# A change to a kernel

A Trainium2 kernel in raw Bass. Each change is traced through the code before it is run; then its result is given, and at the end why.

## The inputs

From the reference program:

~~~python
kernel_name = 'mk_seq_postln_d1_jaxref_r8_f17f9a'
_drawn_inputs = setup_inputs
def setup_inputs(seed: int=0):
    np.random.seed(seed)
    _w = jnp.asarray
    def _L0_attn_setup():
        import jax, jax.numpy as jnp
        import numpy as np
        H, KV, HD, HID = (32, 8, 128, 512)
        THETA, FACTOR, HI_FF, LO_FF, ORIG_MAX = (500000.0, 8.0, 4.0, 1.0, 1024)
        def _llama3_inv_freq():
            inv = 1.0 / THETA ** (np.arange(0, HD, 2, dtype=np.float64) / HD)
            wavelen = 2.0 * np.pi / inv
            low_wl = ORIG_MAX / LO_FF
            high_wl = ORIG_MAX / HI_FF
            smooth = (ORIG_MAX / wavelen - LO_FF) / (HI_FF - LO_FF)
            scaled = np.where(wavelen > low_wl, inv / FACTOR, inv)
            mid = (wavelen <= low_wl) & (wavelen >= high_wl)
            scaled = np.where(mid, (1 - smooth) * inv / FACTOR + smooth * inv, scaled)
            return scaled.astype(np.float32)
        def _rope_cos_sin(T):
            inv = _llama3_inv_freq()
            pos = np.arange(T, dtype=np.float32)
            freqs = pos[:, None] * inv[None, :]
            emb = np.concatenate([freqs, freqs], axis=-1)
            return (jnp.asarray(np.cos(emb)), jnp.asarray(np.sin(emb)))
        def _rotate_half(x):
            x1, x2 = jnp.split(x, 2, axis=-1)
            return jnp.concatenate([-x2, x1], axis=-1)
        key = jax.random.key(seed)
        ks = jax.random.split(key, 5)
        s = 1.0 / np.sqrt(HID)
        return {'x': jax.random.normal(ks[0], (1, 256, HID), jnp.float32), 'wq': jax.random.normal(ks[1], (HID, H * HD), jnp.float32) * s, 'wk': jax.random.normal(ks[2], (HID, KV * HD), jnp.float32) * s, 'wv': jax.random.normal(ks[3], (HID, KV * HD), jnp.float32) * s, 'wo': jax.random.normal(ks[4], (H * HD, HID), jnp.float32) * s}
    _L0_attn_in = _L0_attn_setup()
    def _L0_ffn_setup():
        import jax, jax.numpy as jnp
        import numpy as np
        RMS_EPS = 1e-05
        key = jax.random.key(seed)
        k1, k2, k3, k4 = jax.random.split(key, 4)
        B, S, H, I = (1, 256, 512, 1792)
        x = jax.random.normal(k1, (B, S, H), dtype=jnp.float32)
        ln_w = jnp.ones((H,), dtype=jnp.float32)
        gate_w = jax.random.normal(k2, (I, H), dtype=jnp.float32) * 0.02
        up_w = jax.random.normal(k3, (I, H), dtype=jnp.float32) * 0.02
        down_w = jax.random.normal(k4, (H, I), dtype=jnp.float32) * 0.02
        return {'x': x, 'ln_w': ln_w, 'gate_w': gate_w, 'up_w': up_w, 'down_w': down_w}
    _L0_ffn_in = _L0_ffn_setup()
    _d = {'L0_attn_x': _L0_attn_in['x'], 'L0_attn_wq': _L0_attn_in['wq'], 'L0_attn_wk': _L0_attn_in['wk'], 'L0_attn_wv': _L0_attn_in['wv'], 'L0_attn_wo': _L0_attn_in['wo'], 'L0_ffn_ln_w': _L0_ffn_in['ln_w'], 'L0_ffn_gate_w': _L0_ffn_in['gate_w'], 'L0_ffn_up_w': _L0_ffn_in['up_w'], 'L0_ffn_down_w': _L0_ffn_in['down_w']}
    _x0 = _d['L0_attn_x']
    _d['L0_attn_x'] = jax.random.normal(jax.random.fold_in(jax.random.key(seed), 1), (1, 1024, 512), dtype=_x0.dtype)
    del _x0
    return _d
def setup_inputs(seed=0):
    import zlib
    import numpy as np
    out = dict(_drawn_inputs(seed))
    spreads = {'L0_ffn_ln_w': (1.0, 0.2)}
    factors = {}
    for name, (base, spread) in spreads.items():
        noise = np.random.default_rng([zlib.crc32(name.encode()), seed]).standard_normal(out[name].shape)
        drawn = base * np.exp(spread * noise) if base else spread * noise
        out[name] = jnp.asarray(drawn.astype(out[name].dtype))
    for name, factor in factors.items():
        out[name] = (out[name] * factor).astype(out[name].dtype)
    return out
~~~

## The kernel

This version passes the check below. Parts that the changes do not touch are left out, as marked.

~~~python
from contextlib import ExitStack
import concourse.bass as bass
from concourse import mybir
F32 = mybir.dt.float32
F32R = mybir.dt.float32r
BF16 = mybir.dt.bfloat16
ALU = mybir.AluOpType
ACT = mybir.ActivationFunctionType
AX = mybir.AxisListType
P = 128
HEADS, KV_HEADS, HD = 32, 8, 128
T, HID, INTER = 1024, 512, 1792
REP = HEADS // KV_HEADS
NT = T // P
NC = HID // P
HALF = T // 2
HT = NT // 2
GROUPS = KV_HEADS
PAIRS = INTER // (2 * P)
LN_EPS = 1e-5
RMS_EPS = 1e-5
MASKED = -3.0e38
class Tally:
# ... lines 24 to 32 stand in the diff
    }
    def __init__(self):
        self.n = dict.fromkeys(self.PER, 0)
        self.marks = {}
# ... lines 37 to 41 left out
    def mark(self, name, kind):
        self.marks[name] = (kind, self.n[kind])
    def marked(self, name):
        return self.at(*self.marks[name])
    def add(self, kind, count=1):
        self.n[kind] += count
    def enter(self, group):
        self.group = group
    def leave(self, iterations):
        self.group = 0
        for kind, per in self.PER.items():
# ... lines 53 to 76 stand in the diff
    width = P * (i + 1)
    if width <= 512:
        return [(0, 0, width)]
    return [(0, 0, width // 2), (512, width // 2, width // 2)]
def layer_kernel(nc, x, wq, wk, wv, wo, ln_w, gate_w, up_w, down_w, cos_t, sin_t, out):
# ... lines 82 to 88 left out
    with ExitStack() as ctx:
        def sb(name, shape, dt=F32):
            return ctx.enter_context(nc.sbuf_tensor(name, [P] + shape, dt))
        def sem(name):
            return ctx.enter_context(nc.semaphore(name))
        y = sb("y", [NT, HID])
        xT_hi, xT_lo = sb("xT_hi", [NC, T], F32R), sb("xT_lo", [NC, T], F32R)
        PT_hi, PT_lo = sb("PT_hi", [12, HALF], F32R), sb("PT_lo", [12, HALF], F32R)
        Q_hi, Q_lo = sb("Q_hi", [2, T], F32R), sb("Q_lo", [2, T], F32R)
        K_hi, K_lo = sb("K_hi", [2, T], F32R), sb("K_lo", [2, T], F32R)
        V_hi, V_lo = sb("V_hi", [NT, HD], F32R), sb("V_lo", [NT, HD], F32R)
        O_hi, O_lo = sb("O_hi", [T], F32R), sb("O_lo", [T], F32R)
        V_stage = sb("V_stage", [T])
        cos_sb, sin_sb = sb("cos_sb", [T]), sb("sin_sb", [T])
        wq_raw, wq_hi, wq_lo = sb("wq_raw", [NC, HD]), sb("wq_hi", [NC, HD], F32R), sb("wq_lo", [NC, HD], F32R)
# ... lines 104 to 110 stand in the diff
        neg_max = sb("neg_max", [4])
        row_sum, row_rcp = sb("row_sum", [2, NT]), sb("row_rcp", [2, NT])
        ln_w_sb = sb("ln_w_sb", [NC])
# ... lines 114 to 116 left out
        eps_ln, eps_rms = sb("eps_ln", [1]), sb("eps_rms", [1])
        def part(tensor, at, shape):
# ... lines 119 to 121 left out
        gT = [part(t, 0, (NC, 2 * P)) for t in (PT_hi, PT_lo)]
        uT = [part(t, NC * 2 * P, (NC, 2 * P)) for t in (PT_hi, PT_lo)]
# ... lines 124 to 130 stand in the diff
        ACC = ctx.enter_context(nc.psum_tensor("ACC", [P, 2, HALF], F32))
        xbank = [[S[:, c // 2, (c % 2) * HALF:(c % 2 + 1) * HALF] for c in range(NC)],
                 [TP[:, 0], TP[:, 1], ACC[:, 0], ACC[:, 1]]]
        def pt_views(dst, i, u, bank):
            blocks = min(4, i + 1 - 4 * u)
# ... lines 136 to 142 stand in the diff
        w_hi_done = sem("w_hi_done")
        wq_done, wkv_done, wo_done = sem("wq_done"), sem("wkv_done"), sem("wo_done")
        xt_done, xt_hi_done, xt_lo_done = sem("xt_done"), sem("xt_hi_done"), sem("xt_lo_done")
        score_done = sem("score_done")
        max_done = sem("max_done")
        exp_done = sem("exp_done")
# ... lines 149 to 157 stand in the diff
        rcp_done = sem("rcp_done")
        stats_done = sem("stats_done")
        var_done = sem("var_done")
        std_done = sem("std_done")
        inv_done = sem("inv_done")
        ln_done = sem("ln_done")
        sq_done = sem("sq_done")
        nx_done = sem("nx_done")
# ... lines 166 to 170 left out
        out_ready, out_done = sem("out_ready"), sem("out_done")
        eps_done = sem("eps_done")
        block = ctx.enter_context(nc.Block())
        @block.sync
        def _(sp):
            for half in range(2):
                rows = slice(half * HT, (half + 1) * HT)
                sp.dma_start(y[:, rows, :], x_v[:, rows, :]).then_inc(x_in[half], 16)
# ... lines 179 to 186 stand in the diff
                sp.dma_start(ln_w_sb[:], ln_w_v).then_inc(ln_w_in, 16)
            sp.dma_start(wo_raw[:], wo[0:HD, :]).then_inc(wo_in, 16)
            sp.dma_start(gate_raw[:], gate_w[0:2 * P, :].rearrange("(a p) k -> p a k", p=P)).then_inc(gate_in, 16)
            sp.dma_start(up_raw[:], up_w[0:2 * P, :].rearrange("(a p) k -> p a k", p=P)).then_inc(up_in, 16)
            def load_wq(h):
                sp.wait_ge(wq_done, h)
                sp.dma_start(wq_raw[:], wq_v[:, :, bass.ds(h * HD, HD)]).then_inc(wq_in, 16)
# ... lines 194 to 232 left out
        def _(pool):
# ... lines 234 to 244 left out
            def split(kind, raw, hi, lo, arrived, done):
# ... lines 246 to 248 left out
                nc.gpsimd.tensor_tensor(lo, raw, hi.bitcast(F32), ALU.subtract).then_inc(done, 1)
# ... lines 250 to 254 left out
            def split_wkv():
                split("wkv", flat(wkv_raw), flat(wkv_hi), flat(wkv_lo), wkv_in, wkv_done)
# ... lines 257 to 310 stand in the diff
            with pool.Fori(0, GROUPS - 1) as g:
                n.enter(g)
                k_slot = pool.snap((g + 1) % 2)
# ... lines 314 to 328 left out
        def _(act_e):
            n = Tally()
            def exponent(j, i):
# ... lines 332 to 335 left out
                if width > 512:
                    src = S[:, slot].rearrange("p (a b) -> p a b", a=2)[:, :, 0:width // 2]
                    dst = dst.rearrange("p (a b) -> p a b", a=2)
# ... lines 339 to 341 left out
            def tp_high(i):
                for u in range(tp_banks(i)):
                    act_e.wait_ge(tp_done, n["pt"] + 1)
# ... lines 345 to 379 stand in the diff
                    nc.scalar.activation(xT_hi[:, c, half * HALF:(half + 1) * HALF], banks[c], ACT.Copy,
# ... lines 381 to 389 stand in the diff
            with act_e.Fori(0, GROUPS - 1) as g:
                n.enter(g)
                k_slot = act_e.snap((g + 1) % 2)
                for j, i in LOOP_STEPS:
                    step(j, i, k_slot)
# ... lines 395 to 401 stand in the diff
                act_e.wait_ge(var_done, (half + 1) * HT)
                cols = slice(half * HT, (half + 1) * HT)
                deviation(cols, mean_var[:, cols, 1], eps_ln, 1.0)
            def rms_deviation(half):
                for t in range(half * HT, (half + 1) * HT):
                    act_e.wait_ge(ln_done, t + 1)
                    if t >= 2:
                        act_e.wait_ge(sq_done, t - 1)
# ... lines 410 to 422 left out
            def activation(p, u):
                half, i2 = divmod(u, 2)
                act_e.wait_ge(gu_done, p * 4 + (u + 1))
                nc.scalar.activation(rope_c[:, u % 2], S[:, u % 2, 0:HALF], ACT.Silu).then_inc(silu_done, 1)
                act_e.wait_ge(prod_done, p * 4 + (u + 1))
                nc.scalar.activation(act[0][:, i2, half * HALF:(half + 1) * HALF], rope_s[:, u % 2], ACT.Copy).then_inc(act_hi_done, 1)
            def pair(p, last=False):
                for u in range(4):
                    activation(p, u)
                    if u in (1, 2):
# ... lines 433 to 439 stand in the diff
            rms_deviation(0)
            gate_up_high(2, tp_base)
# ... lines 442 to 460 left out
        def _(dve):
# ... lines 462 to 474 left out
            def tp_low(i):
                for u in range(tp_banks(i)):
                    dve.wait_ge(tp_hi_done, n["pt"] + 1)
                    hi, src = pt_views(PT_hi, i, u, n.n["pt"] % 2)
# ... lines 479 to 542 stand in the diff
            with dve.Fori(0, GROUPS - 1) as g:
                n.enter(g)
# ... lines 545 to 559 left out
            def product(p, u, first=False):
                dve.wait_ge(silu_done, p * 4 + (u + 1))
                if u >= 2 or not first:
                    dve.wait_ge(act_lo_done, p * 4 + (u - 1))
# ... lines 564 to 571 stand in the diff
                    if u in (1, 2):
                        down_low(u - 1, p * 6 + (tp_base + 4))
                for t in range(NT):
                    down_add(p, t)
# ... lines 576 to 582 stand in the diff
                nc.vector.bn_aggr(mean_var[:, t, :], stats[:, t, :]).then_inc(var_done, 1)
            def inverses(turn, cols):
                dve.wait_ge(std_done, turn)
                nc.vector.reciprocal(inv_spread[:, cols], spread[:, cols]).then_inc(inv_done, 1)
# ... lines 587 to 592 left out
            def xT_low(half):
                for c in range(NC):
                    dve.wait_ge(xt_hi_done, (2 + half) * NC + c + 1)
                    cols = slice(half * HALF, (half + 1) * HALF)
                    nc.vector.scalar_tensor_tensor(out=xT_lo[:, c, cols], in0=xbank[half][c], scalar=ln_w_sb[:, c:c + 1],
                                                   in1=xT_hi[:, c, cols].bitcast(F32), op0=ALU.mult,
                                                   op1=ALU.subtract).then_inc(xt_lo_done, 1)
# ... lines 600 to 624 stand in the diff
            inverses(4, cols[1])
            for t in tiles[1]:
# ... lines 627 to 643 left out
            def finish(t):
                inverses(5 + t, slice(t, t + 1))
# ... lines 646 to 652 stand in the diff
        @block.tensor
        def _(pe):
            n = Tally()
            def product(dst, a, b, start, stop):
                nc.tensor.matmul(dst, a[0], b[0], start=start, stop=False)
                nc.tensor.matmul(dst, a[0], b[1], start=False, stop=False)
                return nc.tensor.matmul(dst, a[1], b[0], start=False, stop=stop)
# ... lines 660 to 677 left out
            def transposes(i, tile):
                pe.wait_ge(exp_done, n.at("tile", tile + 1))
                for u in range(tp_banks(i)):
                    bank = n.n["pt"] % 2
                    if n.n["pt"] >= 2:
                        pe.wait_ge(tp_lo_done, n["pt"] - 1)
                    for b in range(4 * u, min(4 * u + 4, i + 1)):
                        last = nc.tensor.transpose(TP[:, bank, (b % 4) * P:(b % 4 + 1) * P],
                                                   probs[:, tile % 2, b * P:(b + 1) * P], ident[:])
# ... lines 687 to 753 stand in the diff
                        last = nc.tensor.transpose(banks[c][:, t * P:(t + 1) * P],
                                                   src(half * HT + t)[:, c * P:(c + 1) * P], ident[:])
                    last.then_inc(xt_done, 1)
            pe.wait_ge(const_done, 7)
            for half in range(2):
# ... lines 759 to 768 stand in the diff
            with pe.Fori(0, GROUPS - 1) as g:
                n.enter(g)
# ... lines 771 to 792 left out
            def gate_up(p, u, first=False):
# ... lines 794 to 796 left out
                cols, rows = slice(half * HALF, (half + 1) * HALF), slice(i2 * P, (i2 + 1) * P)
                for bank, w in enumerate((gT, uT)):
                    for c in range(NC):
                        last = product(S[:, u % 2, bank * HALF:(bank + 1) * HALF], [a[:, c, rows] for a in w],
                                       [a[:, c, cols] for a in (xT_hi, xT_lo)], c == 0, c == NC - 1)
                last.then_inc(gu_done, 1)
# ... lines 803 to 814 stand in the diff
                    down(p, t)
                    if t < 4 and not last:
                        gate_up_transposes(p + 1, t, p * 6 + (tp_base + 6))
            def pair(p, last=False):
                pe.wait_ge(tp_lo_done, p * 6 + (tp_base + 4))
                for u in range(4):
                    gate_up(p, u)
# ... lines 822 to 842 stand in the diff
            down_transposes(0, 0, tp_base + 4)
# ... lines 844 to 867 left out
def kernel(**inputs):
# ... lines 869 to 877 left out
    for name, a in arrays.items():
        args.append(nc.dram_tensor(name, a.shape, mybir.dt.from_np(a.dtype), kind="ExternalInput").ap())
    args.append(nc.dram_tensor("out_0_dram", (1, T, HID), F32, kind="ExternalOutput").ap())
# ... lines 881 to 883 left out
~~~

## The check

Each version is built for the chip and then run in the instruction-level simulator with its race detector on. The run must end, and the outputs must be finite and agree with the reference within bounds. A version can fail by a data race, a semaphore race, a deadlock, NaN or inf, wrong values, a read of memory that it has not written, or a refusal by the build. The simulator fills memory that was never written with NaN and refuses most reads of bytes that still belong to an earlier tile.

## Change 1, to the kernel above

~~~diff
--- before.py
+++ after.py
@@ -24,9 +24,11 @@
     PER = {
         "tile": REP * NT,
         "pt": REP * 12,
-        "unit": REP * 13 + 2,
+        "x": REP * 4 + 6,
+        "copy": REP * 2 + 4,
+        "split": REP * 2 + 2,
+        "y": REP * NT,
         "rope": REP * 2 + 2,
-        "ohi": REP * 2 + 2,
         "recip": REP * 2,
         "wq": REP, "wo": REP, "wkv": 2,
         "stats": 0,
@@ -53,24 +55,37 @@
             self.n[kind] += per * (iterations - 1)
         for name, (kind, local) in self.marks.items():
             self.marks[name] = (kind, local + self.PER[kind] * (iterations - 1))
+def products(kind, half):
+    return {"pv": HT * (half + 1), "vt": HT}.get(kind, NC)
 def extras(j, i, last=False):
-    if i == 0 and j == REP:
-        return [("v", 1)]
-    if i == 1 and j > 0:
-        return [("pv", 1)]
-    if i in (2, 4) and not (last and j == REP - 1):
-        return [("q", i // 4)]
-    if i == 3 and j % REP == 0:
-        return [("vt", 0), ("vt", 1)]
-    if i == 5 and not last and 1 <= j < REP:
-        return [("k", 0), ("k", 1), ("v", 0)][j - 1:j]
+    if i < 2 and j > 0:
+        return [("pv", 1, i * HT, (i + 1) * HT)]
+    if i == 2 and not (last and j == REP - 1):
+        return [("q", 0, 0, NC)]
+    if i in (3, 4) and not (last and j == REP - 1):
+        return [("q", 1, (i - 3) * NC // 2, (i - 2) * NC // 2)]
+    if i in (5, 6) and j % REP == 0:
+        return [("vt", i - 5, 0, HT)]
+    if i in (5, 6) and j < REP - 1 and not last:
+        return [("k", j - 1, (i - 5) * NC // 2, (i - 4) * NC // 2)]
+    if i in (5, 6) and not last:
+        return [("v", i - 5, 0, NC)]
     if i == 7:
-        return [("pv", 0)]
+        return [("pv", 0, 0, HT)]
     return []
+def finished(j, i, last=False):
+    return [(kind, half) for kind, half, _, end in extras(j, i, last) if end == products(kind, half)]
+def ropes(j, i, ago, last=False):
+    j, i = divmod(j * NT + i - ago, NT)
+    return [(j, kind, half) for kind, half in (finished(j, i, last) if j >= 0 else []) if kind in "qk"]
+def rope_count(j, i, steps, last=False):
+    return sum(len(ropes(j, i, ago, last)) for ago in range(1, steps + 1))
 FIRST_HEAD = [(0, i) for i in range(NT)]
 LOOP_STEPS = [(j, i) for j in range(1, REP + 1) for i in range(NT)]
 LAST_STEPS = [(j, i) for j in range(1, REP) for i in range(NT)]
-TAIL = [("y", 0), ("pv", 1)] + [("y", t) for t in range(1, NT)]
+START = [("q", 0), ("k", 0), ("k", 1), ("v", 0), ("v", 1), ("q", 1)]
+def y_bank(t, tail=False):
+    return t % 2 if tail and t >= 2 else 1
 def tp_banks(i):
     return i // 4 + 1
 def score_chunks(i):
@@ -104,7 +119,7 @@
         wkv_raw, wkv_hi, wkv_lo = sb("wkv_raw", [NC, HD]), sb("wkv_hi", [NC, HD], F32R), sb("wkv_lo", [NC, HD], F32R)
         wo_raw, wo_hi, wo_lo = sb("wo_raw", [HID]), sb("wo_hi", [2, HID], F32R), sb("wo_lo", [2, HID], F32R)
         probs = sb("probs", [2, T])
-        rope_c, rope_s, rope_sum = sb("rope_c", [2, HALF]), sb("rope_s", [2, HALF]), sb("rope_sum", [2, HALF])
+        qk_raw, rope_c, rope_s = sb("qk_raw", [2, HALF]), sb("rope_c", [2, HALF]), sb("rope_s", [2, HALF])
         gate_raw, up_raw = sb("gate_raw", [2, HID]), sb("up_raw", [2, HID])
         ident = sb("ident", [P])
         ident_bf, mask_bf = sb("ident_bf", [P], BF16), sb("mask_bf", [P], BF16)
@@ -124,7 +139,7 @@
         dT = [part(t, NC * 4 * P, (2, HID)) for t in (PT_hi, PT_lo)]
         act = [part(t, NC * 4 * P + 2 * HID, (2, T)) for t in (PT_hi, PT_lo)]
         nx = [b[:, k * HID:(k + 1) * HID] for b in (cos_sb, sin_sb) for k in range(2)]
-        nx += [rope_sum[:, 0], rope_sum[:, 1]] + [w[:].rearrange("p a b -> p (a b)") for w in (wq_raw, wkv_raw)]
+        nx += [qk_raw[:, 0], qk_raw[:, 1]] + [w[:].rearrange("p a b -> p (a b)") for w in (wq_raw, wkv_raw)]
         down_raw = part(probs, 0, (NC, 2 * P))
         S = ctx.enter_context(nc.psum_tensor("S", [P, 2, T], F32))
         TP = ctx.enter_context(nc.psum_tensor("TP", [P, 2, HALF], F32))
@@ -136,7 +151,8 @@
             row = (0 if i < HT else HT) + 4 * u
             col = (i % HT) * P
             return dst[:, row:row + blocks, col:col + P], TP[:, bank, 0:blocks * P].rearrange("p (a b) -> p a b", b=P)
-        x_in, table_in, ln_w_in = [sem("x_in0"), sem("x_in1")], sem("table_in"), sem("ln_w_in")
+        x_in = [sem("x_in0"), sem("x_in1")]
+        cos_in, sin_in, ln_w_in = sem("cos_in"), sem("sin_in"), sem("ln_w_in")
         wq_in, wkv_in, wo_in = sem("wq_in"), sem("wkv_in"), sem("wo_in")
         gate_in, up_in, down_in = sem("gate_in"), sem("up_in"), sem("down_in")
         const_done = sem("const_done")
@@ -149,9 +165,14 @@
         tp_done = sem("tp_done")
         tp_hi_done = sem("tp_hi_done")
         tp_lo_done = sem("tp_lo_done")
-        unit_done = sem("unit_done")
-        unit_free = sem("unit_free")
-        unit_hi_done = sem("unit_hi_done")
+        x_done = sem("x_done")
+        copy_done = sem("copy_done")
+        split_hi_done = sem("split_hi_done")
+        split_done = sem("split_done")
+        y_done = sem("y_done")
+        y_free = sem("y_free")
+        rope_c_done = sem("rope_c_done")
+        rope_s_done = sem("rope_s_done")
         rope_sum_done = sem("rope_sum_done")
         rope_hi_done = sem("rope_hi_done")
         rope_lo_done = sem("rope_lo_done")
@@ -179,8 +200,8 @@
                 if half == 0:
                     sp.dma_start(wq_raw[:], wq_v[:, :, 0:HD]).then_inc(wq_in, 16)
                     sp.dma_start(wkv_raw[:], wk_v[:, :, 0:HD]).then_inc(wkv_in, 16)
-            sp.dma_start(cos_sb[:], cos_t).then_inc(table_in, 16)
-            sp.dma_start(sin_sb[:], sin_t).then_inc(table_in, 16)
+            sp.dma_start(cos_sb[:], cos_t).then_inc(cos_in, 16)
+            sp.dma_start(sin_sb[:], sin_t).then_inc(sin_in, 16)
             sp.wait_ge(wkv_done, 1)
             sp.dma_start(wkv_raw[:], wv_v[:, :, 0:HD]).then_inc(wkv_in, 16)
             with nc.allow_non_contiguous_dma(reason="512 words, once"):
@@ -257,54 +278,67 @@
             def split_wo():
                 slot = n.n["wo"] % 2
                 split("wo", wo_raw[:], wo_hi[:, slot], wo_lo[:, slot], wo_in, wo_done)
-            def rope_add():
-                r = n.n["rope"] % 2
-                pool.wait_ge(unit_free, n["unit"] + 1)
+            def rope_cos(half):
+                r, cols = n.n["rope"] % 2, slice(half * HALF, (half + 1) * HALF)
+                pool.wait_ge(copy_done, n["copy"] + 1)
                 if n.n["rope"] >= 2:
                     pool.wait_ge(rope_lo_done, n["rope"] - 1)
-                nc.gpsimd.tensor_tensor(rope_sum[:, r], rope_c[:, r], rope_s[:, r], ALU.add).then_inc(rope_sum_done, 1)
+                nc.gpsimd.tensor_tensor(rope_c[:, r], qk_raw[:, r], cos_sb[:, cols], ALU.mult).then_inc(rope_c_done, 1)
                 n.add("rope")
-            def rope_low(hi, lo):
-                r = (n.n["rope"] - 1) % 2
-                pool.wait_ge(rope_hi_done, n["rope"])
-                nc.gpsimd.tensor_tensor(lo, rope_sum[:, r], hi.bitcast(F32), ALU.subtract).then_inc(rope_lo_done, 1)
+            def rope_add(ago=0):
+                r = (n.n["rope"] - 1 - ago) % 2
+                pool.wait_ge(rope_c_done, n["rope"] - ago)
+                pool.wait_ge(rope_s_done, (n["rope"] - ago) * 2)
+                nc.gpsimd.tensor_tensor(rope_c[:, r], rope_c[:, r], rope_s[:, r], ALU.add).then_inc(rope_sum_done, 1)
+            def rope_low(hi, lo, ago=0):
+                r = (n.n["rope"] - 1 - ago) % 2
+                pool.wait_ge(rope_hi_done, n["rope"] - ago)
+                nc.gpsimd.tensor_tensor(lo, rope_c[:, r], hi.bitcast(F32), ALU.subtract).then_inc(rope_lo_done, 1)
             def half_of(a, slot, half):
                 return a[:, slot, half * HALF:(half + 1) * HALF]
             def k_half(a, slot, half):
                 return a[:, bass.ds(slot, 1), half * HALF:(half + 1) * HALF].rearrange("p a b -> p (a b)")
+            def qk_halves(j, kind, half, k_slot):
+                if kind == "q":
+                    return [half_of(a, (j + 1) % 2, half) for a in (Q_hi, Q_lo)]
+                return [k_half(a, k_slot, half) for a in (K_hi, K_lo)]
             def step(j, i, k_slot, last=False):
-                before = n["unit"]
+                for _ in ropes(j, i, 2, last):
+                    rope_add(rope_count(j, i, 1, last))
+                for which in ropes(j, i, 3, last):
+                    rope_low(*qk_halves(*which, k_slot), rope_count(j, i, 2, last))
                 if i == 3:
-                    pool.wait_ge(unit_done, before)
+                    if j > 0:
+                        pool.wait_ge(y_done, n["y"])
                     split_wo()
                 if i == 5 and not (last and j >= REP - 2):
-                    pool.wait_ge(unit_done, before)
+                    pool.wait_ge(x_done, n["x"])
                     split_wq()
                 if i == 1 and not last and j in (1, 3):
-                    pool.wait_ge(unit_done, before)
+                    pool.wait_ge(x_done, n["x"])
                     split_wkv()
-                for kind, a in extras(j, i, last):
+                for kind, half in finished(j, i, last):
                     if kind in "qk":
+                        rope_cos(half)
+                    n.add("copy", kind in "qkv")
+                    n.add("x")
+                n.add("y", j > 0)
+            def start(units):
+                for kind, half in units:
+                    if kind in "qk":
+                        rope_cos(half)
                         rope_add()
-                    if kind == "q":
-                        rope_low(half_of(Q_hi, (j + 1) % 2, a), half_of(Q_lo, (j + 1) % 2, a))
-                    if kind == "k":
-                        rope_low(k_half(K_hi, k_slot, a), k_half(K_lo, k_slot, a))
-                    n.add("unit")
-                n.add("unit", j > 0)
+                        rope_low(*[half_of(a, 0, half) for a in ((Q_hi, Q_lo) if kind == "q" else (K_hi, K_lo))])
+                    n.add("copy")
+                    n.add("x")
             split_wq()
             split_wkv()
-            for hi, lo, half in ((Q_hi, Q_lo, 0), (K_hi, K_lo, 0), (K_hi, K_lo, 1)):
-                rope_add()
-                rope_low(half_of(hi, 0, half), half_of(lo, 0, half))
-                n.add("unit")
-            pool.wait_ge(unit_done, 3)
+            pool.wait_ge(cos_in, 16)
+            start(START[:3])
+            pool.wait_ge(x_done, 3)
             split_wkv()
-            n.add("unit", 2)
-            rope_add()
-            rope_low(half_of(Q_hi, 0, 1), half_of(Q_lo, 0, 1))
-            n.add("unit")
-            pool.wait_ge(unit_done, 6)
+            start(START[3:])
+            pool.wait_ge(x_done, 6)
             split_wq()
             for j, i in FIRST_HEAD:
                 step(j, i, 0)
@@ -345,35 +379,37 @@
                     dst, src = pt_views(PT_hi, i, u, n.n["pt"] % 2)
                     nc.scalar.activation(dst, src, ACT.Copy).then_inc(tp_hi_done, 1)
                     n.add("pt")
-            def rope_high(hi):
-                act_e.wait_ge(rope_sum_done, n["rope"] + 1)
-                nc.scalar.activation(hi, rope_sum[:, n.n["rope"] % 2], ACT.Copy).then_inc(rope_hi_done, 1)
-                n.add("rope")
-            def unit_high(dst):
-                act_e.wait_ge(unit_done, n["unit"] + 1)
-                nc.scalar.activation(dst, ACC[:, n.n["unit"] % 2], ACT.Copy).then_inc(unit_hi_done, 1)
-            pending = []
-            def flush():
-                while pending:
-                    rope_high(pending.pop(0))
-            def extra_high(j, ex, k_slot):
-                for kind, a in ex:
-                    if kind == "pv":
-                        unit_high(O_hi[:, a * HALF:(a + 1) * HALF])
-                    if kind == "vt":
-                        unit_high(V_hi[:, a * HT:(a + 1) * HT, :].rearrange("p a b -> p (a b)"))
-                    if kind == "q":
-                        pending.append(Q_hi[:, (j + 1) % 2, a * HALF:(a + 1) * HALF])
-                    if kind == "k":
-                        pending.append(K_hi[:, bass.ds(k_slot, 1), a * HALF:(a + 1) * HALF].rearrange("p a b -> p (a b)"))
-                    n.add("unit")
+            def rope_high(hi, ago=0):
+                act_e.wait_ge(rope_sum_done, n["rope"] - ago)
+                nc.scalar.activation(hi, rope_c[:, (n.n["rope"] - 1 - ago) % 2], ACT.Copy).then_inc(rope_hi_done, 1)
+            def copy_out(kind, half, bank=0):
+                act_e.wait_ge(x_done, n["x"] + 1)
+                dst = qk_raw[:, n.n["rope"] % 2] if kind in "qk" else V_stage[:, half * HALF:(half + 1) * HALF]
+                if kind in "qk" and n.n["rope"] >= 2:
+                    act_e.wait_ge(rope_sum_done, n["rope"] - 1)
+                nc.scalar.activation(dst, ACC[:, bank], ACT.Copy).then_inc(copy_done, 1)
+                n.add("rope", kind in "qk")
+                n.add("x")
+            def split_high(kind, half):
+                act_e.wait_ge(x_done, n["x"] + 1)
+                dst = O_hi[:, half * HALF:(half + 1) * HALF] if kind == "pv" else \
+                    V_hi[:, half * HT:(half + 1) * HT, :].rearrange("p a b -> p (a b)")
+                nc.scalar.activation(dst, ACC[:, 0], ACT.Copy).then_inc(split_hi_done, 1)
+                n.add("x")
             def step(j, i, k_slot, last=False):
                 if not (last and (j, i) == LAST_STEPS[-1]):
                     exponent(j + (i + 1) // NT, (i + 1) % NT)
-                flush()
-                extra_high(j, extras(j, i, last), k_slot)
+                for kind, half in finished(j, i, last):
+                    if kind in "qkv":
+                        copy_out(kind, half)
+                    else:
+                        split_high(kind, half)
                 tp_high(i)
-                n.add("unit", j > 0)
+                for head, kind, half in ropes(j, i, 2, last):
+                    cols = slice(half * HALF, (half + 1) * HALF)
+                    hi = Q_hi[:, (head + 1) % 2, cols] if kind == "q" else \
+                        K_hi[:, bass.ds(k_slot, 1), cols].rearrange("p a b -> p (a b)")
+                    rope_high(hi, rope_count(j, i, 1, last) + len(ropes(j, i, 0, last)))
             def xT_high(half, count, banks, scale=False):
                 for c in range(NC):
                     act_e.wait_ge(xt_done, count + c + 1)
@@ -381,9 +417,10 @@
                                          scale=ln_w_sb[:, c:c + 1] if scale else 1.0).then_inc(xt_hi_done, 1)
             xT_high(0, 0, xbank[1])
             xT_high(1, NC, xbank[0])
-            for hi, half in ((Q_hi, 0), (K_hi, 0), (K_hi, 1), (Q_hi, 1)):
-                rope_high(hi[:, 0, half * HALF:(half + 1) * HALF])
-            n.add("unit", 6)
+            for u, (kind, half) in enumerate(START):
+                copy_out(kind, half, u % 2)
+                if kind in "qk":
+                    rope_high((Q_hi if kind == "q" else K_hi)[:, 0, half * HALF:(half + 1) * HALF])
             exponent(0, 0)
             for j, i in FIRST_HEAD:
                 step(j, i, 0)
@@ -395,7 +432,7 @@
             n.leave(GROUPS - 1)
             for j, i in LAST_STEPS:
                 step(j, i, 0, last=True)
-            extra_high(REP, TAIL, 0)
+            split_high("pv", 1)
             def deviation(cols, squares, eps, scale):
                 nc.scalar.activation(spread[:, cols], squares, ACT.Sqrt, bias=eps[:], scale=scale).then_inc(std_done, 1)
             def layer_deviation(half):
@@ -433,7 +470,7 @@
                         down_high(u - 1, p * 6 + (tp_base + 4))
                 for k in range(0 if last else 4):
                     gate_up_high(k, p * 6 + (tp_base + 6))
-            act_e.wait_ge(eps_done, 2)
+            act_e.wait_ge(eps_done, 1)
             layer_deviation(0)
             gate_up_high(0, tp_base)
             gate_up_high(1, tp_base)
@@ -479,64 +516,61 @@
                     lo, _ = pt_views(PT_lo, i, u, n.n["pt"] % 2)
                     nc.vector.tensor_tensor(lo, src, hi.bitcast(F32), ALU.subtract).then_inc(tp_lo_done, 1)
                     n.add("pt")
-            def rope(half):
-                bank, r = n.n["unit"] % 2, n.n["rope"] % 2
-                cols = slice(half * HALF, (half + 1) * HALF)
-                dve.wait_ge(unit_done, n["unit"] + 1)
-                if n.n["rope"] >= 2:
-                    dve.wait_ge(rope_sum_done, n["rope"] - 1)
-                nc.vector.tensor_tensor(rope_c[:, r], ACC[:, bank], cos_sb[:, cols], ALU.mult)
-                h = HD // 2
-                nc.vector.tensor_tensor(rope_s[0:h, r], ACC[h:P, bank], sin_sb[h:P, cols], ALU.mult)
-                nc.vector.tensor_tensor(rope_s[h:P, r], ACC[0:h, bank], sin_sb[0:h, cols], ALU.mult).then_inc(unit_free, 1)
-                n.add("rope")
-                n.add("unit")
-            def unit_low(hi, lo):
-                dve.wait_ge(unit_hi_done, n["ohi"] + 1)
-                nc.vector.tensor_tensor(lo, ACC[:, n.n["unit"] % 2], hi.bitcast(F32), ALU.subtract).then_inc(unit_free, 1)
-                n.add("ohi")
-                n.add("unit")
+            def rope_sin(part, half):
+                r, cols, h = (n.n["rope"] - 1) % 2, slice(half * HALF, (half + 1) * HALF), HD // 2
+                src, dst = (slice(h, P), slice(0, h)) if part == 0 else (slice(0, h), slice(h, P))
+                if part == 0:
+                    dve.wait_ge(copy_done, n["copy"])
+                nc.vector.tensor_tensor(rope_s[dst, r], qk_raw[src, r], sin_sb[src, cols], ALU.mult).then_inc(rope_s_done, 1)
+            def copied(kind):
+                n.add("copy")
+                n.add("rope", kind in "qk")
+            def split_low(kind, half, head):
+                dve.wait_ge(split_hi_done, n["split"] + 1)
+                hi, lo = [a[:, half * HALF:(half + 1) * HALF] for a in (O_hi, O_lo)] if kind == "pv" else \
+                    [a[:, half * HT:(half + 1) * HT, :].rearrange("p a b -> p (a b)") for a in (V_hi, V_lo)]
+                nc.vector.tensor_tensor(lo, ACC[:, 0], hi.bitcast(F32), ALU.subtract).then_inc(split_done, 1)
+                n.add("split")
+                if kind == "pv":
+                    reciprocals(head, half)
             def reciprocals(head, half):
                 rows = slice(half * HT, (half + 1) * HT)
                 nc.vector.reciprocal(row_rcp[:, head % 2, rows], row_sum[:, head % 2, rows]).then_inc(rcp_done, 1)
                 n.add("recip")
-            def extra(ex, head=0):
-                for kind, a in ex:
-                    if kind in "qk":
-                        rope(a)
-                    if kind == "v":
-                        dve.wait_ge(unit_done, n["unit"] + 1)
-                        nc.vector.tensor_copy(V_stage[:, a * HALF:(a + 1) * HALF], ACC[:, n.n["unit"] % 2]).then_inc(unit_free, 1)
-                        n.add("unit")
-                    if kind == "vt":
-                        tiles = slice(a * HT, (a + 1) * HT)
-                        unit_low(V_hi[:, tiles, :].rearrange("p a b -> p (a b)"), V_lo[:, tiles, :].rearrange("p a b -> p (a b)"))
-                    if kind == "pv":
-                        unit_low(O_hi[:, a * HALF:(a + 1) * HALF], O_lo[:, a * HALF:(a + 1) * HALF])
-                        reciprocals(head, a)
-                    if kind == "y":
-                        dve.wait_ge(unit_done, n["unit"] + 1)
-                        dve.wait_ge(rcp_done, n["recip"])
-                        nc.vector.scalar_tensor_tensor(out=y[:, a, :], in0=ACC[:, n.n["unit"] % 2],
-                                                       scalar=row_rcp[:, head % 2, a:a + 1], in1=y[:, a, :],
-                                                       op0=ALU.mult, op1=ALU.add).then_inc(unit_free, 1)
-                        n.add("unit")
+            def add_rows(t, head, tail=False):
+                dve.wait_ge(y_done, n["y"] + 1)
+                dve.wait_ge(rcp_done, n["recip"])
+                nc.vector.scalar_tensor_tensor(out=y[:, t, :], in0=ACC[:, y_bank(t, tail)],
+                                               scalar=row_rcp[:, head % 2, t:t + 1], in1=y[:, t, :],
+                                               op0=ALU.mult, op1=ALU.add).then_inc(y_free, 1)
+                n.add("y")
             def step(j, i, last=False):
                 if not (last and (j, i) == LAST_STEPS[-1]):
                     maximum((i + 1) % NT)
-                extra(extras(j, i, last), j if i == 7 else j - 1)
+                for kind, half in finished(j, i, last):
+                    if kind in "qkv":
+                        copied(kind)
+                    else:
+                        split_low(kind, half, j - half)
                 tp_low(i)
                 if j > 0:
-                    extra([("y", i)], j - 1)
+                    add_rows(i, j - 1)
+                for ago in (1, 0):
+                    for _, _, half in ropes(j, i, ago, last):
+                        rope_sin(ago, half)
             nc.vector.memset(eps_ln[:], LN_EPS).then_inc(eps_done, 1)
-            nc.vector.memset(eps_rms[:], RMS_EPS).then_inc(eps_done, 1)
             for half in range(2):
                 for c in range(NC):
                     dve.wait_ge(xt_hi_done, half * NC + c + 1)
                     cols = slice(half * HALF, (half + 1) * HALF)
                     nc.vector.tensor_tensor(xT_lo[:, c, cols], xbank[1 - half][c], xT_hi[:, c, cols].bitcast(F32), ALU.subtract).then_inc(xt_lo_done, 1)
-            dve.wait_ge(table_in, 32)
-            extra([("q", 0), ("k", 0), ("k", 1), ("v", 0), ("v", 1), ("q", 1)])
+            dve.wait_ge(sin_in, 16)
+            for kind, half in START:
+                copied(kind)
+                if kind in "qk":
+                    rope_sin(0, half)
+                    rope_sin(1, half)
+            nc.vector.memset(eps_rms[:], RMS_EPS).then_inc(y_free, 1)
             maximum(0)
             for j, i in FIRST_HEAD:
                 step(j, i)
@@ -564,8 +598,8 @@
                 nc.vector.tensor_tensor(rope_s[:, u % 2], S[:, u % 2, HALF:2 * HALF], rope_c[:, u % 2],
                                         ALU.mult).then_inc(prod_done, 1)
             def down_add(p, t):
-                dve.wait_ge(unit_done, p * NT + (unit_base + t + 1))
-                nc.vector.tensor_tensor(y[:, t, :], ACC[:, (unit_base + t) % 2], y[:, t, :], ALU.add).then_inc(unit_free, 1)
+                dve.wait_ge(y_done, p * NT + (y_base + t + 1))
+                nc.vector.tensor_tensor(y[:, t, :], ACC[:, t % 2], y[:, t, :], ALU.add).then_inc(y_free, 1)
             def pair(p):
                 for u in range(4):
                     product(p, u)
@@ -576,7 +610,7 @@
                     if t < 4:
                         gate_up_low(t, p * 6 + (tp_base + 6))
             def variances(t, rows_done):
-                dve.wait_ge(unit_free, rows_done)
+                dve.wait_ge(y_free, rows_done + 1)
                 nc.vector.bn_stats(stats[:, t, :], y[:, t, :]).then_inc(stats_done, 1)
                 n.add("stats")
                 dve.wait_ge(stats_done, n["stats"])
@@ -600,25 +634,30 @@
             tiles = [range(HT), range(HT, NT)]
             cols = [slice(0, HT), slice(HT, NT)]
             dve.wait_ge(ln_w_in, 16)
-            extra(TAIL[:2 + HT - 1], REP - 1)
+            add_rows(0, REP - 1, tail=True)
+            split_low("pv", 1, REP - 1)
+            for t in range(1, HT):
+                add_rows(t, REP - 1, tail=True)
             for t in tiles[0]:
-                variances(t, n["unit"])
+                variances(t, n["y"])
             inverses(1, cols[0])
             for t in tiles[0]:
                 layer_norm(t).then_inc(ln_done, 1)
             gate_up_low(0, tp_base)
             gate_up_low(1, tp_base)
-            extra([("y", 4), ("y", 5)], REP - 1)
+            for t in (4, 5):
+                add_rows(t, REP - 1, tail=True)
             inverses(2, cols[0])
             for t in tiles[0]:
                 rms_norm(t)
             gate_up_low(2, tp_base)
             gate_up_low(3, tp_base)
-            extra([("y", 6), ("y", 7)], REP - 1)
-            unit_base = n["unit"]
+            for t in (6, 7):
+                add_rows(t, REP - 1, tail=True)
+            y_base = n["y"]
             xT_low(0)
             for t in tiles[1]:
-                variances(t, unit_base)
+                variances(t, y_base)
             inverses(3, cols[1])
             for t in tiles[1]:
                 layer_norm(t).then_inc(ln_done, 1)
@@ -646,7 +685,7 @@
                 layer_norm(t).then_inc(out_ready, 1)
             for t in range(NT):
                 down_add(PAIRS - 1, t)
-                variances(t, unit_base + (PAIRS - 1) * NT + t + 1)
+                variances(t, y_base + (PAIRS - 1) * NT + t + 1)
                 if t >= 1:
                     finish(t - 1)
             finish(NT - 1)
@@ -687,67 +726,67 @@
                     last.then_inc(tp_done, 1)
                     n.add("pt")
                 n.mark(("pt", i), "pt")
-            def unit():
-                if n.n["unit"] >= 2:
-                    pe.wait_ge(unit_free, n["unit"] - 1)
-                bank = ACC[:, n.n["unit"] % 2]
-                n.add("unit")
-                return bank
-            def project(w, half):
-                acc = unit()
-                cols = slice(half * HALF, (half + 1) * HALF)
-                for c in range(NC):
-                    last = product(acc, [a[:, c, :] for a in w], [a[:, c, cols] for a in (xT_hi, xT_lo)],
-                                   c == 0, c == NC - 1)
-                last.then_inc(unit_done, 1)
-            def extra(ex):
-                for kind, a in ex:
+            def other(kind, half, begin, end, bank=0):
+                acc, count = ACC[:, bank], products(kind, half)
+                if begin == 0 and ("bank", bank) in n.marks:
+                    pe.wait_ge(copy_done if n.marks["bank", bank][0] == "copy" else split_done, n.marked(("bank", bank)))
+                if begin == 0 and kind in "qkv":
                     if kind == "q":
                         pe.wait_ge(wq_done, n["wq"] + 1)
-                        project((wq_hi, wq_lo), a)
-                        n.add("rope")
-                        n.mark(("q", a), "rope")
-                        n.add("wq", a)
-                    if kind in "kv":
+                    else:
                         pe.wait_ge(wkv_done, n["wkv"] + 1)
-                        project((wkv_hi, wkv_lo), a)
-                        n.add("rope", kind == "k")
-                        n.add("wkv", a)
+                if begin == 0 and kind == "pv":
+                    pe.wait_ge(tp_lo_done, n.marked(("pt", HT * (half + 1) - 1)))
+                for k in range(begin, end):
+                    if kind in "qkv":
+                        w = (wq_hi, wq_lo) if kind == "q" else (wkv_hi, wkv_lo)
+                        cols = slice(half * HALF, (half + 1) * HALF)
+                        last = product(acc, [a[:, k, :] for a in w], [a[:, k, cols] for a in (xT_hi, xT_lo)],
+                                       k == 0, k == count - 1)
                     if kind == "vt":
-                        acc = unit()
-                        for b in range(HT):
-                            key = (a * HT + b) * P
-                            last = nc.tensor.transpose(acc[:, b * P:(b + 1) * P], V_stage[:, key:key + P], ident[:])
-                        last.then_inc(unit_done, 1)
+                        key = (half * HT + k) * P
+                        last = nc.tensor.transpose(acc[:, k * P:(k + 1) * P], V_stage[:, key:key + P], ident[:])
                     if kind == "pv":
-                        pe.wait_ge(tp_lo_done, n.marked(("pt", HT * (a + 1) - 1)))
-                        acc = unit()
-                        keys = HT * (a + 1)
-                        for k in range(keys):
-                            skip = max(0, k - HT * a) * P
-                            row = HT * a + k
-                            last = product(acc[:, skip:HALF], [v[:, k, :] for v in (V_hi, V_lo)],
-                                           [p[:, row, skip:HALF] for p in (PT_hi, PT_lo)], k == 0, k == keys - 1)
-                        last.then_inc(unit_done, 1)
-                        n.mark(("pv", a), "unit")
-                    if kind == "y":
-                        if a % HT == 0:
-                            pe.wait_ge(unit_free, n.marked(("pv", a // HT)))
-                        pe.wait_ge(wo_done, n["wo"] + 1)
-                        acc = unit()
-                        cols = slice(a * P, (a + 1) * P)
-                        slot = n.n["wo"] % 2
-                        product(acc, (O_hi[:, cols], O_lo[:, cols]), (wo_hi[:, slot], wo_lo[:, slot]), True, True).then_inc(unit_done, 1)
-                        n.add("wo", a == NT - 1)
+                        skip = max(0, k - HT * half) * P
+                        row = HT * half + k
+                        last = product(acc[:, skip:HALF], [v[:, k, :] for v in (V_hi, V_lo)],
+                                       [p[:, row, skip:HALF] for p in (PT_hi, PT_lo)], k == 0, k == count - 1)
+                if end < count:
+                    return
+                last.then_inc(x_done, 1)
+                released = "copy" if kind in "qkv" else "split"
+                n.add(released)
+                n.mark(("bank", bank), released)
+                if kind == "pv":
+                    n.mark((kind, half), released)
+                if kind in "qk":
+                    n.add("rope")
+                    n.mark((kind, half), "rope")
+                if half == 1 and kind in "qkv":
+                    n.add("wq" if kind == "q" else "wkv")
+            def rows(t, tail=False):
+                if t % HT == 0:
+                    pe.wait_ge(split_done, n.marked(("pv", t // HT)))
+                pe.wait_ge(wo_done, n["wo"] + 1)
+                bank = y_bank(t, tail)
+                if tail and t == 2:
+                    pe.wait_ge(split_done, n.marked(("pv", 1)))
+                else:
+                    pe.wait_ge(y_free, n["y"] + (0 if tail and t > 2 else 1))
+                cols, slot = slice(t * P, (t + 1) * P), n.n["wo"] % 2
+                product(ACC[:, bank], (O_hi[:, cols], O_lo[:, cols]), (wo_hi[:, slot], wo_lo[:, slot]), True, True).then_inc(y_done, 1)
+                n.add("y")
+                n.add("wo", t == NT - 1)
             def step(j, i, slots, last=False):
                 tile = n.n["tile"] - 1
                 if not (last and (j, i) == LAST_STEPS[-1]):
                     following = j + (i + 1) // NT
                     scores(following, (i + 1) % NT, slots[following // REP])
-                extra(extras(j, i, last))
+                for part in extras(j, i, last):
+                    other(*part)
                 transposes(i, tile)
                 if j > 0:
-                    extra([("y", i)])
+                    rows(i)
             def transpose_rows(src, half, banks):
                 for c in range(NC):
                     for t in range(HT):
@@ -759,10 +798,11 @@
                 pe.wait_ge(x_in[half], 16)
                 transpose_rows(lambda t: y[:, t, :], half, xbank[1 - half])
             pe.wait_ge(xt_lo_done, NC)
-            extra([("q", 0), ("k", 0)])
-            n.mark(("q", 0), "rope")
-            pe.wait_ge(xt_lo_done, 2 * NC)
-            extra([("k", 1), ("v", 0), ("v", 1), ("q", 1)])
+            for u, (kind, half) in enumerate(START):
+                if u == 2:
+                    n.mark(("q", 0), "rope")
+                    pe.wait_ge(xt_lo_done, 2 * NC)
+                other(kind, half, 0, NC, bank=u % 2)
             scores(0, 0, 0)
             for j, i in FIRST_HEAD:
                 step(j, i, (0, 0))
@@ -803,12 +843,12 @@
             def down(p, t):
                 if t % HT == 0:
                     pe.wait_ge(act_lo_done, p * 4 + (2 + t // HT * 2))
-                pe.wait_ge(unit_free, p * NT + (unit_base + t - 1))
+                pe.wait_ge(y_free, p * NT + (y_base + t))
                 cols = slice(t * P, (t + 1) * P)
                 for i2 in range(2):
-                    last = product(ACC[:, (unit_base + t) % 2], [a[:, i2, cols] for a in act], [a[:, i2, :] for a in dT],
+                    last = product(ACC[:, t % 2], [a[:, i2, cols] for a in act], [a[:, i2, :] for a in dT],
                                    i2 == 0, i2 == 1)
-                last.then_inc(unit_done, 1)
+                last.then_inc(y_done, 1)
             def downs(p, last=False):
                 pe.wait_ge(tp_lo_done, p * 6 + (tp_base + 6))
                 for t in range(NT):
@@ -822,21 +862,26 @@
                     if u in (1, 2):
                         down_transposes(p, u - 1, p * 6 + (tp_base + 4))
                 downs(p, last)
-            extra(TAIL[:2 + HT - 1])
+            rows(0, tail=True)
+            other("pv", 1, 0, NT)
+            for t in range(1, HT):
+                rows(t, tail=True)
             gate_up_transposes(0, 0, tp_base)
             gate_up_transposes(0, 1, tp_base)
-            extra([("y", 4), ("y", 5)])
+            for t in (4, 5):
+                rows(t, tail=True)
             gate_up_transposes(0, 2, tp_base)
             gate_up_transposes(0, 3, tp_base)
-            extra([("y", 6), ("y", 7)])
-            unit_base = n["unit"]
+            for t in (6, 7):
+                rows(t, tail=True)
+            y_base = n["y"]
             pe.wait_ge(nx_done, HT)
             transpose_rows(lambda t: nx[t], 0, xbank[0])
             pe.wait_ge(xt_lo_done, 3 * NC)
             pe.wait_ge(tp_lo_done, tp_base + 4)
             gate_up(0, 0, first=True)
             pe.wait_ge(nx_done, NT)
-            pe.wait_ge(unit_free, unit_base)
+            pe.wait_ge(y_free, y_base + 1)
             transpose_rows(lambda t: nx[t], 1, xbank[1])
             gate_up(0, 1, first=True)
             pe.wait_ge(xt_lo_done, 4 * NC)
~~~

### Trace

1. Diff in order.
   - `PER` drops `unit` and `ohi` and gains x=22, copy=12, split=10, y=32.
   - `extras` becomes (kind, half, begin, end) pieces, with `finished`, `ropes`, `rope_count`, `START` and `y_bank`.
   - `qk_raw` replaces `rope_sum` (same size, also in `nx`).
   - `table_in` splits into `cos_in` and `sin_in`, and new semaphores replace `unit_*`.
   - Pool takes the cosine product and adds in place in `rope_c`.
   - Act copies q/k/v out of ACC.
   - DVE keeps the sine halves, `split_low` and `add_rows`.
   - PE gets `other` (bank 0) and `rows` (bank 1), a new tail, and `down` on bank `t % 2`.
   - `eps_rms` is set later and increments `y_free`.

2. Do the periods match the loop body, j=1..4? Per body: pv 8, q 8, k 2, v 2, vt 2, so x=22. copy=8+2+2=12, split=8+2=10, y=32, rope=8+2=10. All equal `PER`. The string tests hold too: "vt" and "pv" are not substrings of "qkv".

3. Pieces. pv half 1 runs (0,4) then (4,8), q half 1 runs (0,2) then (2,4), and k is split likewise. `finished` compares end with 8, 4 and 4, so each unit finishes once. No other unit enters bank 0 between two pieces: i=0/1, 3/4 and 5/6 are adjacent. Scores, transposes and rows in between write other banks, so the `start` clear of another bank does not touch the partial sum.

4. Bank 0 reuse. `begin == 0` waits for the last release, copy or split. Does the mark carried into the loop fit every group? Before the loop it is ("split", 3): vt0, vt1, pv0. The body ends with pv0 at (4,7), local 13, which is 3 plus one period, same kind. It closes. The bank 1 mark would be wrong after `leave`, but `other` names bank 1 only in START.

5. START: banks 0,1,0,1,0,1. The first two have no mark, yet ACC was `xbank[1]` for x half 0; `pe.wait_ge(xt_lo_done, NC)` orders that. k1 waits copy 1, v0 copy 2, v1 copy 3, q1 copy 4. v0 also needs `wkv_done` 2, which Pool gives after `x_done` 3 and k1's `rope_low`. Act copies k1 and runs its `rope_high` before copying v0, so no circle appears.

6. First `rows` on bank 1 after q1 was there: it waits `y_free` ≥ 1. That increment is the `eps_rms` memset, behind q1's `rope_sin(0, half)`, which waited `copy_done` 6. So Act's read of bank 1 has finished. Act's use of `eps_rms` also follows, through `y_free` (waited in `variances`) and `var_done`; `eps_done` 1 suffices for `eps_ln`.

7. Rope buffers, two slots.
   - Copy number R+2 into `qk_raw` waits `rope_sum_done` R. That sum waited `rope_c_done` R and `rope_s_done` 2R, so both readers are finished.
   - `rope_s` is rewritten by DVE only after that copy, so the Pool add that read it is over.
   - `rope_c` is rewritten by Pool after `rope_lo_done` R, which includes Act's read.
   - The in-place add waits `rope_c_done`, so Pool's own completion is covered.

8. Delays. q0, q1 and k finish at i=2, 4, 6. At Pool step 5, `rope_low` of q0 has `rope_count(j,5,2)`=1 since q1 finished at 4: slot and wait are n-1, correct. At Act step 4 the current q1 is already counted, and `len(ropes(j,i,0))`=1 subtracts it. DVE part 1 runs one step later with unchanged n, because finishes are never adjacent. Across the loop edge, ago ≤ 3 reaches (0,5..7) or (4,5..7), vt and pv in both cases. At (0,0) a negative j gives an empty list.

9. Sine operands: inputs `qk_raw[src]` and `sin_sb[src]` start on the same partition, 64 or 0, with the output in the other half. This is the previous formula. Pool touches only SBUF, respecting the Trainium skill's PSUM page, where GpSimd cannot reach PSUM.

10. Could the longer rope path starve scores? q0's low part comes at Pool step 5 and is needed at PE step (j,7). q1's comes at Pool step 7 and is needed at (j+1,3). The body of `scores` is left out. If it waited on ("q",1) for every i above 3, the mark reset at (j,4) would make tile 6 wait on Pool step 7. The printed lines do not show that, and no fault can be rested on it.

11. V path. v0 and v1 are copied at (3,5),(3,6). vt at (4,5) waits q1's copy at (4,4), a later copy on the same Act counter, so `V_stage` is ready. V is rewritten after pv1 of head 3 at (4,1), through `x_done`. The TensorE page of the Trainium skill says matmuls complete in program order. pv0 at (4,7) waits vt1's split.

12. Weights. `split_wq` at i=5 waits x through q1. `split_wkv` at (1,1) and (3,1) waits all x before the unfinished pv1, with v1 or k1 included. `split_wo` waits y through row 2 of this head; its target slot belonged to the head before, whose row 7 is done. None of these waits includes work behind it.

13. Recips. Half 0 of head j is formed at (j,7), half 1 of j-1 at (j,1), matching `j - half`. Row 0 at (j,0) needs only half 0. Each follows `split_hi_done`, behind the Act exponents for those rows.

14. Tail. Rows 0 and 1 use bank 1 with a full wait. Row 2 uses bank 0 after the split of pv1. Row 3 (bank 1) waits `y_free` ≥ B+3: memset plus B+2 rows, so row 1 is released. Row 4 likewise waits for row 2. Act issues `split_high("pv", 1)` and DVE `split_low` after row 0; both match PE order.

15. FFN. `down` waits p*8+y_base+t, leaving one row outstanding in the other bank; 8 is even, so alternation holds across pairs. Before the half 1 transposes into ACC, `y_free` ≥ y_base+1 drains all rows. `variances` uses rows+1, also in the last pair. `nx` over `cos_sb` and `qk_raw` is written long after Pool's last rope; `rope_lo_done`, the scores and `score_done` order it.

16. Weighing: every printed count balances, each bank has a release, and no cycle was found. The riskiest new access is Pool's in-place `rope_c` add beside Act's refill of `qk_raw`. It is closed by `act_e.wait_ge(rope_sum_done, n["rope"] - 1)` and the paired `rope_c_done` and `rope_s_done` waits. The remaining doubt is the unseen wait in `scores`. The forecast is a pass.

Verdict before the run: it passes the check (chance of passing: 83 in 100).

### Result

The version passed the check.

## Why change 1 passed

A near version failed with a data race:

~~~text
RaceCondition: Single-core race (core 0)
READ(cos_sb) without proper synchronization with prior op WRITE(cos_sb) that updates table_in to 16, but this READ only waited on table_in >= 0. The prior op is SDMA packets on HWDGE queue of SP (qSPDynamicHW) engines 0,1,2,3,4,5,6,7,8,9,10,11,12,13,14,15 (#4 on engine 0).
Prior Instruction I-56 :  SP DMACopy out=[dt.float32@cos_sb_set:[[1024, 128], [1, 1024]]] in=[dt.float32@in_cos_dram_set:[[1024, 128], [1, 1024]]] queue=qSPDynamicHW mode=Copy oob_is_err=True cce_op=AluOpType.bypass single_packet=False ant_dge_precooked=True  update:S[table_in]+=16
[cut]
~~~

From that version to this one:

~~~diff
--- before.py
+++ after.py
@@ -152,5 +152,6 @@
             col = (i % HT) * P
             return dst[:, row:row + blocks, col:col + P], TP[:, bank, 0:blocks * P].rearrange("p (a b) -> p a b", b=P)
-        x_in, table_in, ln_w_in = [sem("x_in0"), sem("x_in1")], sem("table_in"), sem("ln_w_in")
+        x_in = [sem("x_in0"), sem("x_in1")]
+        cos_in, sin_in, ln_w_in = sem("cos_in"), sem("sin_in"), sem("ln_w_in")
         wq_in, wkv_in, wo_in = sem("wq_in"), sem("wkv_in"), sem("wo_in")
         gate_in, up_in, down_in = sem("gate_in"), sem("up_in"), sem("down_in")
@@ -200,6 +201,6 @@
                     sp.dma_start(wq_raw[:], wq_v[:, :, 0:HD]).then_inc(wq_in, 16)
                     sp.dma_start(wkv_raw[:], wk_v[:, :, 0:HD]).then_inc(wkv_in, 16)
-            sp.dma_start(cos_sb[:], cos_t).then_inc(table_in, 16)
-            sp.dma_start(sin_sb[:], sin_t).then_inc(table_in, 16)
+            sp.dma_start(cos_sb[:], cos_t).then_inc(cos_in, 16)
+            sp.dma_start(sin_sb[:], sin_t).then_inc(sin_in, 16)
             sp.wait_ge(wkv_done, 1)
             sp.dma_start(wkv_raw[:], wv_v[:, :, 0:HD]).then_inc(wkv_in, 16)
@@ -333,4 +334,5 @@
             split_wq()
             split_wkv()
+            pool.wait_ge(cos_in, 16)
             start(START[:3])
             pool.wait_ge(x_done, 3)
@@ -563,5 +565,5 @@
                     cols = slice(half * HALF, (half + 1) * HALF)
                     nc.vector.tensor_tensor(xT_lo[:, c, cols], xbank[1 - half][c], xT_hi[:, c, cols].bitcast(F32), ALU.subtract).then_inc(xt_lo_done, 1)
-            dve.wait_ge(table_in, 32)
+            dve.wait_ge(sin_in, 16)
             for kind, half in START:
                 copied(kind)
~~~

The change makes Pool a new reader of `cos_sb`, in `nc.gpsimd.tensor_tensor(rope_c[:, r], qk_raw[:, r], cos_sb[:, cols], ALU.mult)`. Before the change DVE made that read, behind `dve.wait_ge(table_in, 32)`. That wait holds DVE only. Pool's first product waits on `copy_done`, which Act raises after copying ACC, and no table load stands in that chain.

The near version kept the DVE wait and gave Pool none. Its message says the read of `cos_sb` "only waited on table_in >= 0" against the SP DMA that updates `table_in` to 16. It does not print the reader, which is likely Pool's first cosine product. In the passing version `pool.wait_ge(cos_in, 16)` stands before `start(START[:3])`, and DVE keeps `dve.wait_ge(sin_in, 16)` for the sine table.

The split into two semaphores matters as well. The DMA page says that two DMAs in flight on one semaphore can fill each other's count, so 16 on a shared `table_in` would not prove that the cosine table had landed. A Pool wait for 32 would also order the read (not run).

The rule, from the message and the DMA page: a reader must be ordered behind the DMA that wrote the bytes, and that DMA's full completion count shows that they have landed.

On a chip. No chip run of this version is shown, and a pass in the simulator leaves that open.

The trace in hindsight. The forecast was right. Steps 4 to 8 and 14 carried it: the bank 0 mark of 3 plus one period of 10, the `y_free` memset offset, the two-slot rope reuse and the tail banks all recount correctly. The gap is an omission: step 1 notes that `table_in` splits and that Pool takes the cosine product, but no later step asks what orders Pool's first read of `cos_sb` behind its load. Step 16 names the `rope_c` add as the riskiest access instead. Step 10 rested on the left-out body of `scores`; the pass settles that doubt for the simulator.

To carry over. When a read of a DMA-loaded table moves to another engine, check that the new engine has its own ordering behind the load's full count, and that a wait for 16 is on a semaphore which no other DMA in flight together with the load increments.
